# A change to a kernel

A Trainium2 kernel in raw Bass. Each change is traced through the code before it is run; then its result is given, and at the end why.

## The inputs

From the reference program:

~~~python
kernel_name = 'mk_seq_preln_d1_jaxref_r4_4a358e'
~~~

The reference program's inputs, by name, type and shape:

~~~text
L0_attn_x: float32 [32, 512, 256]
L0_attn_attn_norm_w: float32 [1, 256]
L0_attn_ffn_norm_w: float32 [1, 256]
L0_attn_Wq: float32 [1, 256, 256]
L0_attn_Wk: float32 [1, 256, 64]
L0_attn_Wv: float32 [1, 256, 64]
L0_attn_Wo: float32 [1, 256, 256]
L0_attn_Wg: float32 [1, 256, 688]
L0_attn_Wu: float32 [1, 256, 688]
L0_attn_Wd: float32 [1, 688, 256]
L0_attn_m_norm_w: float32 [3, 256]
L0_attn_Win: float32 [3, 256, 512]
L0_attn_conv_w: float32 [3, 256, 4]
L0_attn_conv_b: float32 [3, 256]
L0_attn_Wx: float32 [3, 256, 288]
L0_attn_A_log: float32 [3, 256, 16]
L0_attn_Dp: float32 [3, 256]
L0_attn_Wout: float32 [3, 256, 256]
L0_ffn_Wg: float32 [8, 256]
L0_ffn_ln_scale: float32 [8, 256]
L0_ffn_ln_bias: float32 [8, 256]
L0_ffn_W1: float32 [8, 256, 64]
L0_ffn_b1: float32 [8, 64]
L0_ffn_W2: float32 [8, 64, 256]
L0_ffn_b2: float32 [8, 256]
~~~

## The kernel

This version passes the check below. Parts that the changes do not touch are left out, as marked.

~~~python
from contextlib import ExitStack
import concourse.bass as bass
from concourse import mybir
F32 = mybir.dt.float32
BF16 = mybir.dt.bfloat16
ALU = mybir.AluOpType
ACT = mybir.ActivationFunctionType
AX = mybir.AxisListType
P = 128
EPS_RMS = 1e-6
EPS_LN = 1e-5
MASKED = -1e30
def layered_block_kernel(nc, x, attn_norm_w, ffn_norm_w, Wq, Wk, Wv, Wo, Wg, Wu, Wd, m_norm_w, Win, conv_w,
                         conv_b, Wx, A_log, Dp, Wout, gate_W, ln_scale, ln_bias, W1, b1, W2, b2, out):
    B, T, D = x.shape
    HF = D // P
    NC = T // P
    NH, HD = 16, D // 16
    NKV = Wk.shape[2] // HD
    NL = Win.shape[0]
    NS = A_log.shape[2]
# ... lines 22 to 25 left out
    NE, _, EH = W1.shape
    ET = NE * EH // P
    G = NS // 2
    SCALE = float(HD) ** -0.5
    PRODUCTS = [(0, 0), (0, 1), (1, 0), (1, 1), (0, 2), (2, 0)]
    KR = len(PRODUCTS) * HD
    ctx = ExitStack()
    with ctx:
        def sb(name, shape, dt=F32):
            return ctx.enter_context(nc.sbuf_tensor(name, shape, dt))
        sems = []
        def sem(name):
            s = ctx.enter_context(nc.semaphore(name))
            sems.append(s)
            return s
        win = sb("win", [P, NL, HF, 2 * D])
        wxd = sb("wxd", [P, NL, HF, D + 2 * NS])
        wxbc = sb("wxbc", [P, NL, HF, 3 * 2 * NS])
        wout = sb("wout", [P, NL, HF, D])
        wq = sb("wq", [P, HF, D])
        wk = sb("wk", [P, HF, P])
        wv = sb("wv", [P, HF, NKV * HD])
        wo = sb("wo", [P, NKV // 2, D])
        wg = sb("wg", [P, HF, FF])
        wu = sb("wu", [P, HF, FF])
        wd = sb("wd", [P, FT, D])
        w1 = sb("w1", [P, HF, NE * EH])
        w2 = sb("w2", [P, ET, D])
        b2r = sb("b2r", [NE, D])
# ... lines 55 to 61 left out
        aneg = sb("aneg", [P, NL, HF, NS])
# ... lines 63 to 66 left out
        identb = sb("identb", [P, P], BF16)
        mean_w = sb("mean_w", [P, P])
        maskq = sb("maskq", [P, P], BF16)
        maskk = sb("maskk", [P, P], BF16)
        selbc = sb("selbc", [P, 2 * NS, P], BF16)
        sele = sb("sele", [NE, NE * EH], BF16)
        rank_w = sb("rank_w", [P, NC, NE])
        epsc = sb("epsc", [P, 3])
        res = sb("res", [P, HF, T])
        tA = sb("tA", [P, HF, T])
        tB = sb("tB", [P, HF, T])
        rs = sb("rs", [P, T])
        xbp = sb("xbp", [P, HF, KC - 1 + T])
        delta = xbp[:, :, KC - 1:KC - 1 + T]
        sz = sb("sz", [P, HF, T])
        xc = sb("xc", [P, HF, T])
        bcs = sb("bcs", [P, T], BF16)
        bcr = rs[0:4 * NS, :]
# ... lines 85 to 90 stand in the diff
        lg = sb("lg", [P, NC, NE])
        lmx = sb("lmx", [P, NC, 1])
        oh = sb("oh", [P, NC, NE])
        oht = sz[0:NE, 0, :]
        ohtb = sz[:, 1, :].bitcast(BF16)[0:NE, 0:T]
        hres = sb("hres", [P, HF, T])
        hA = sb("hA", [P, HF, T])
        xio = hA[:].rearrange("p h t -> p (h t)").rearrange("p (c d) -> p c d", c=NC)
        hxn = sb("hxn", [P, HF, T])
        x0h = hxn
        hrs = sb("hrs", [P, T])
        parts = sb("parts", [P, 3, HF + 1, T], BF16)
        of = parts[:].rearrange("p a h t -> p (a h t)").bitcast(F32)[:, 0:NKV * T].rearrange(
            "p (g t) -> p g t", g=NKV)
        qst = sb("qst", [P, NH, T], BF16)
        kst = sb("kst", [P, NKV, T], BF16)
        vp = sb("vp", [P, NC, NKV, 2 * HD])
        side = sb("side", [P, 2])
        prob = sb("prob", [P, 4 * (2 * T - P)])
        rest = prob[:, 0:3 * T].rearrange("p (h t) -> p h t", t=T)
        hms = prob[:, 0:T]
        mx = sb("mx", [P, NC, NH])
        negm = parts[0:NH, 0, 0, :]
# ... lines 114 to 119 stand in the diff
        def gate_tile(m):
            return gb[:, m, :]
        hb = ctx.enter_context(nc.psum_tensor("hb", [P, 3, T], F32))
        bb = ctx.enter_context(nc.psum_tensor("bb", [P, 2, T], F32))
        cbk = ctx.enter_context(nc.psum_tensor("cbk", [P, T], F32))
        yb = ctx.enter_context(nc.psum_tensor("yb", [P, 2, T], F32))
        half = lambda v: v.rearrange("(h p) -> p h", p=P)
        s_load = sem("s_load")
        e_store = sem("e_store")
        s_b1 = sem("s_b1")
        s_ae = sem("s_ae")
        s_dve0 = sem("s_dve0")
        s_pool0 = sem("s_pool0")
        loads = [
            (win[:], Win.rearrange("l (h p) n -> p l h n", p=P)),
            (wxd[:], Wx.rearrange("l (h p) n -> p l h n", p=P)),
            (wout[:], Wout.rearrange("l (h p) n -> p l h n", p=P)),
            (wq[:], Wq[0].rearrange("(h p) n -> p h n", p=P)),
# ... lines 138 to 150 left out
        for h in range(HF):
            rows = slice(h * P, h * P + P)
            loads += [
                (w1[:, h, :].rearrange("p (e n) -> p e n", e=NE), W1[:, rows, :].rearrange("e p n -> p e n")),
                (gwt[:, h, :], gate_W[:, rows].rearrange("e p -> p e")),
                (lns[:, h, :], ln_scale[:, rows].rearrange("e p -> p e")),
                (lnb[:, h, :], ln_bias[:, rows].rearrange("e p -> p e")),
                (mnw[:, :, h], m_norm_w[:, rows].rearrange("l p -> p l")),
                (cw[:, :, h, :], conv_w[:, rows, :].rearrange("l p k -> p l k")),
                (cb[:, :, h], conv_b[:, rows].rearrange("l p -> p l")),
                (dp[:, :, h], Dp[:, rows].rearrange("l p -> p l")),
                (aneg[:, :, h, :], A_log[:, rows, :].rearrange("l p n -> p l n")),
            ]
        for j in range(4):
            for e in range(2):
                row = 32 * j + e * HD
                loads.append((wo[row:row + HD], Wo[0].rearrange("(b e j i) n -> e j i b n", e=2, j=4, i=HD)[e, j]))
        with nc.Block() as block:
            @block.sync
            def _(sp):
                for dst, src in loads:
                    with nc.allow_non_contiguous_dma(reason="small columns, once"):
                        sp.dma_start(dst, src).then_inc(s_load, 16)
            @block.gpsimd
            def _(pool):
# ... lines 176 to 183 left out
                for t in (ident, identb, maskq, maskk, selbc, sele):
# ... lines 185 to 189 left out
                for part in range(3):
                    select(selbc[:], 1.0, ALU.not_equal, -2 * NS * part, [[-1, 2 * NS], [0, P]], 1)
                select(sele[:].rearrange("e (a n) -> e a n", a=NE), 1.0, ALU.not_equal, 0,
                       [[-1, NE], [0, EH]], 1)
                link(pool.memset(mean_w[:], 1.0 / D))
# ... lines 195 to 199 left out
            def _(pe):
                pe.wait_ge(s_load, 16 * len(loads))
                for m in range(ET):
                    for h in range(HF):
                        last = pe.matmul(cbk[:, m * NE:(m + 1) * NE], w1[:, h, m * P:(m + 1) * P],
# ... lines 205 to 207 left out
            def _(dve):
# ... lines 209 to 221 left out
                dve.memset(bcs[:], 0.0).then_inc(e_store, 16)
                dve.memset(qst[KR:P].bitcast(F32), 0.0)
                link(dve.memset(kst[KR:P].bitcast(F32), 0.0))
                dve.memset(kst[KR:KR + 1, :, :], 1.0)
                dve.wait_ge(s_pool0, 8)
                for e in range(2):
                    dve.tensor_reduce(side[:, e:e + 1], ident[:].rearrange("p (j e i) -> p e j i", e=2, i=HD)[:, e],
# ... lines 229 to 236 left out
                for k in range(3):
                    dve.tensor_copy(wxbc[:, :, :, k * 2 * NS:(k + 1) * 2 * NS], wxd[:, :, :, D:D + 2 * NS])
# ... lines 239 to 241 left out
                for m in range(ET):
                    for a in range(P // EH):
                        rows = slice(a * EH, (a + 1) * EH)
                        e = m * (P // EH) + a
                        dve.tensor_tensor(b1c[rows, m:m + 1], b1c[rows, m:m + 1],
                                          cbk[rows, m * NE + e:m * NE + e + 1], ALU.add)
# ... lines 248 to 252 left out
        t_own = sem("t_own")
# ... lines 254 to 256 left out
        t_ln = sem("t_ln")
        t_rs = sem("t_rs")
        t_cen = sem("t_cen")
        t_xn = sem("t_xn")
        t_xb = sem("t_xb")
        t_z = sem("t_z")
        t_xbp = sem("t_xbp")
        t_zc = sem("t_zc")
        t_zs = sem("t_zs")
        t_conv = sem("t_conv")
        t_xc = sem("t_xc")
        t_bc = sem("t_bc")
        t_dl = sem("t_dl")
        t_split = sem("t_split")
        t_vr = sem("t_vr")
        t_abs = sem("t_abs")
        t_delta = sem("t_delta")
# ... lines 274 to 281 stand in the diff
        weighed = [sem("weighed0"), sem("weighed1")]
        weighed_last = sem("weighed_last")
        summed = sem("summed")
        t_yg = sem("t_yg")
        t_out = sem("t_out")
        e_x0 = sem("e_x0")
        e_lg = sem("e_lg")
        e_oh = sem("e_oh")
        e_oht = sem("e_oht")
        e_ohc = sem("e_ohc")
        e_hp = sem("e_hp")
        e_mask = sem("e_mask")
        e_gelu = sem("e_gelu")
        e_hm = sem("e_hm")
        e_w2 = sem("e_w2")
        e_fin = sem("e_fin")
        e_ft = sem("e_ft")
# ... lines 299 to 301 left out
        h_x0 = sem("h_x0")
        h_cen = sem("h_cen")
        h_x0w = sem("h_x0w")
# ... lines 305 to 314 left out
        h_lo2 = sem("h_lo2")
        h_qkw = sem("h_qkw")
        h_qks = sem("h_qks")
# ... lines 318 to 322 left out
        h_nm = sem("h_nm")
        h_nmw = sem("h_nmw")
        h_nms = sem("h_nms")
# ... lines 326 to 343 left out
        EXPN = [len(b) for b in EXPB]
        NB = 3
        def exp_unit(s):
            return sum(EXPN) * (s // NC) + sum(EXPN[0:s % NC])
        PL = 2 * G + 4
        POINTS = NL * PL + 10
        ATTEND = [(s, part) for s in range(NH) for part in range(2 if s % NC < 2 else 1)]
        HEAD = ([("load",), ("centre",), ("var",), ("scale",), ("norm",)]
                + [("q", j) for j in range(3)] + [("qk",), ("mid",), ("v",)]
                + [("max", h) for h in range(NH)] + [("maxrow",)]
                + [("attend", s, part) for s, part in ATTEND] + [("last",)]
                + [("wo", j) for j in range(HF)] + [("fms",), ("fnorm",)]
                + [("gate", m) for m in range(FT)] + [("silu",)] + [("up", m) for m in range(FT)]
                + [("down", m) for m in range(FT)])
        PLACE = [0, 1, 2, 3, 5, 6, 7, 8, 9, 10, 11, 15, 16, 16, 17, 18, 21, 22, 22, 22, 24, 24, 24, 24,
                 24, 24, 24, 24, 26, 28, 29, 30, 30, 31, 32, 32, 34, 35, 36, 38, 39, 39, 41, 44, 45, 45, 45, 47,
                 50, 51, 52, 53, 53, 55, 55, 57, 58, 58, 59, 59, 60, 62, 62, 63, 64, 64, 65, 68, 68, 68, 69, 69,
# ... lines 361 to 366 stand in the diff
            do_h, do_t = head is not None, tail is not None
            def beside(point, steps):
                if do_h:
                    for name, *which in BESIDE[point]:
# ... lines 371 to 397 stand in the diff
                    sp.wait_ge(weighed_last, NL)
                    sp.dma_start(x0t[:].rearrange("p h t -> p (h t)"),
                                 x0_dram[bass.ds(tail, 1)].rearrange("b p t -> (b p) t")).then_inc(e_x0, 16)
                    sp.wait_ge(e_fc, 2)
                    sp.sem_clear(e_store)
                    sp.dma_start(out[bass.ds(tail, 1)].rearrange("b (c p) d -> p (b c) d", p=P),
                                 state[0][:].rearrange("p h n t -> p (h n t)")[:, 0:NC * D]
                                 .rearrange("p (c d) -> p c d", c=NC)).then_inc(e_store, 16)
            def pe_program(pe):
                def project(dst, w, src, cols, n=P, stop=True):
                    for h in range(HF):
                        last = pe.matmul(dst, w[:, h, cols:cols + n], src[:, h, :], start=(h == 0),
                                         stop=(h == HF - 1))
                    return last
                def stat(dst, src):
                    for h in range(HF):
                        last = pe.matmul(dst, mean_w[:], src[:, h, :], start=(h == 0), stop=(h == HF - 1))
                    return last
                def both(w, src, ready, l, done):
                    for h in range(HF):
                        pe.wait_ge(ready, HF * l + h + 1)
                        for j in range(HF):
                            last = pe.matmul(bb[:, j, :], w[:, h, j * P:(j + 1) * P], src[:, h, :],
                                             start=(h == 0), stop=(h == HF - 1))
                            if h == HF - 1:
                                last.then_inc(done, 1)
                def pre(l):
                    wl = win[:, l]
                    for j in range(HF):
                        pe.wait_ge(t_res, HF * l + j + 1)
                        pe.matmul(bb[:, j, :], wl[:, 0, j * P:(j + 1) * P], res[:, 0, :], start=True, stop=False)
                        pe.wait_ge(t_sq, HF * l + j + 1)
                        last = pe.matmul(yb[:, 0, :], mean_w[:], tA[:, j, :], start=(j == 0), stop=(j == HF - 1))
                    last.then_inc(t_stat, 1)
                    for j in range(HF):
# ... lines 433 to 438 stand in the diff
                    for h in range(HF):
                        pe.wait_ge(t_xc, HF * l + h + 1)
                        for j in range(HF):
                            last = pe.matmul(bb[:, j, :], wxd[:, l, h, j * P:(j + 1) * P], xc[:, h, :],
                                             start=(h == 0), stop=(h == HF - 1))
                            if h == HF - 1:
                                last.then_inc(t_dl, 1)
                        if h == 0:
                            pe.wait_ge(t_zc, HF * l + 1)
                        last = pe.matmul(cbk[0:3 * 2 * NS, :], wxbc[:, l, h, :], xc[:, h, :], start=(h == 0),
                                         stop=(h == HF - 1))
                    last.then_inc(t_bc, 1)
                def spread_b(l, g):
                    k = G * l + g
                    if g == 0:
                        pe.wait_ge(t_split, l + 1)
                        pe.wait_ge(t_delta, HF * (l + 1))
                    for j in range(2):
                        if g > 0:
# ... lines 458 to 468 stand in the diff
                    pe.matmul(yb[:, 0, :], ident[:], state[k % 3][:, 0, 0, :], start=(g == 0), stop=(g == G - 1))
                    if g < G - 1:
                        pe.wait_ge(weighed[1], (G - 1) * l + g + 1)
                    else:
                        pe.wait_ge(weighed_last, l + 1)
                    for j in range(2):
                        last = pe.matmul(yb[:, 1, :], ident[:], state[k % 3][:, 1, j, :],
                                         start=(g == 0 and j == 0), stop=(g == G - 1 and j == 1))
                    last.then_inc(summed, 1)
                def post(l):
                    both(wout[:, l], tA, t_yg, l, t_out)
                def experts_norm():
                    pe.wait_ge(t_res, HF * (NL + 1) + 1)
                    stat(yb[:, 0, :], x0t).then_inc(t_stat, 1)
                    beside(PL * NL, steps)
                    pe.wait_ge(t_sq, HF * NL + 1)
                    stat(yb[:, 1, :], tA).then_inc(t_stat, 1)
                    pe.wait_ge(t_cen, 1)
                    for c in range(NC):
                        for h in range(HF):
                            last = pe.matmul(cbk[:, c * NE:(c + 1) * NE], tB[:, h, c * P:(c + 1) * P],
# ... lines 490 to 492 left out
                def experts():
                    beside(PL * NL + 2, steps)
                    pe.wait_ge(e_oh, 1)
                    for c in range(NC):
                        last = pe.transpose(cbk[0:NE, c * P:(c + 1) * P], oh[:, c, :], ident[:])
# ... lines 498 to 521 left out
                    for b in range(2):
                        for c in range(2):
                            for h in range(HF):
                                last = pe.transpose(yb[:, b, c * D + h * P:c * D + h * P + P],
                                                    tA[:, h, (2 * b + c) * P:(2 * b + c + 1) * P], ident[:])
                        last.then_inc(e_ft, 1)
                def h_load():
                    pe.wait_ge(h_x, 16)
                    for h in range(HF):
                        for c in range(NC):
                            last = pe.transpose(hb[:, h, c * P:(c + 1) * P], xio[:, c, h * P:(h + 1) * P],
                                                ident[:])
                    last.then_inc(h_tr, 1)
                def h_mean():
                    pe.wait_ge(h_x0, 1)
                    stat(hb[:, 2, :], x0h).then_inc(h_stat, 1)
# ... lines 538 to 546 left out
                def h_values():
                    pe.wait_ge(h_lo2, 1)
# ... lines 549 to 553 left out
                def h_max(h):
                    if h == 0:
                        pe.wait_ge(h_vp, 1)
                        pe.wait_ge(h_qks, 32 * len(PRODUCTS))
                    for b in range(NB):
                        if h > 0:
                            pe.wait_ge(h_mx, NB * (h - 1) + b + 1)
                        for col, c in MAXB[b]:
                            n = (c + 1) * P
                            pe.matmul(hb[:, b, col:col + n], qst[0:KR, h, c * P:n], kst[0:KR, h // 4, 0:n],
# ... lines 564 to 572 left out
                def h_attend(s, part):
                    a, c = divmod(s, NC)
                    n = T - c * P
                    if s == 0:
                        pe.wait_ge(h_nms, 16)
                    for b, heads in list(enumerate(EXPB[c]))[2 * part:2 * part + 2]:
# ... lines 579 to 581 left out
                        for i, j in enumerate(heads):
                            pe.matmul(hb[:, w % 2, i * n:(i + 1) * n], kst[:, a, c * P:(c + 1) * P],
                                      qst[:, 4 * a + j, c * P:T], start=True, stop=False)
# ... lines 585 to 600 left out
                def h_attn_out(j):
                    pe.wait_ge(h_on, NKV)
                    for a in range(0, NKV, 2):
                        last = pe.matmul(hb[:, j, :], wo[:, a // 2, j * P:(j + 1) * P], of[:, a, :],
                                         start=(a == 0), stop=(a == NKV - 2))
# ... lines 606 to 618 left out
                    project(hb[0:n, m % 3, :], wu, hxn, m * P, n).then_inc(h_u, 1)
                def h_ffn_down(m):
                    n = P if m < FT - 1 else FR
                    if m == 0:
                        pe.wait_ge(h_h, FT)
                    for j in range(HF):
                        last = pe.matmul(hb[:, j, :], wd[0:n, m, j * P:(j + 1) * P], gate_tile(m)[0:n],
                                         start=(m == 0), stop=(m == FT - 1))
                    if m == FT - 1:
                        last.then_inc(h_wd, 1)
                steps = {"load": h_load, "centre": h_mean, "var": lambda: h_norm(1, 0),
                         "q": h_qk, "v": h_values, "max": h_max, "maxrow": h_maxrow, "attend": h_attend,
                         "last": lambda: h_weigh(NH - 1), "wo": h_attn_out, "fms": lambda: h_norm(2, 2),
                         "gate": h_ffn_gate, "up": h_ffn_up, "down": h_ffn_down}
                if do_t:
                    for l in range(NL):
                        pre(l)
                        beside(PL * l + 1, steps)
# ... lines 637 to 653 stand in the diff
                        post(l)
                    experts_norm()
                    experts()
                else:
                    for point in range(POINTS):
                        beside(point, steps)
            def act_program(act):
                def exp_and_log():
                    act.preload_act_table_set("natural_log_exp_and_others")
                def root(dst, src, eps, ln, rs_sem, n):
                    act.activation(dst, src, ACT.Ln, bias=epsc[:, eps:eps + 1]).then_inc(ln, 1)
                    act.wait_ge(ln, n)
                    act.activation(dst, dst, ACT.Exp, scale=-0.5).then_inc(rs_sem, 1)
                def pre(l):
                    for h in range(HF):
                        act.wait_ge(t_res, HF * l + h + 1)
                        act.activation(tA[:, h, :], res[:, h, :], ACT.Square).then_inc(t_sq, 1)
                    act.wait_ge(t_stat, l + 1)
# ... lines 672 to 674 left out
                    for h, z in enumerate((cbk[:], yb[:, 1, :])):
                        act.wait_ge(t_z, HF * l + h + 1)
                        act.activation(sz[:, h, :], z, ACT.Copy).then_inc(t_zc, 1)
# ... lines 678 to 682 left out
                def softplus(l):
                    for h in range(HF):
                        act.wait_ge(t_dl, HF * l + h + 1)
                        act.activation(tA[:, h, :], bb[:, h, :], ACT.Abs).then_inc(t_abs, 1)
                    for h in range(HF):
                        act.wait_ge(t_abs, 3 * HF * l + h + 1)
                        act.activation(tA[:, h, :], tA[:, h, :], ACT.Exp, scale=-1.0).then_inc(t_abs, 1)
                    for h in range(HF):
                        act.wait_ge(t_abs, 3 * HF * l + HF + h + 1)
                        act.activation(tA[:, h, :], tA[:, h, :], ACT.Ln, bias=epsc[:, 2:3]).then_inc(t_abs, 1)
                def decays(l, g, h):
                    k = G * l + g
                    if g == 0:
                        act.wait_ge(t_delta, HF * l + h + 1)
                    elif k >= 2:
                        act.wait_ge(scanned, scans(k - 2))
                    for j in range(2):
# ... lines 700 to 712 stand in the diff
                    act.activation(tA[:], tB[:], ACT.Square).then_inc(t_sq, 1)
                    act.wait_ge(t_stat, NL + 2)
                    root(rs[:], yb[:, 1, :], 1, t_ln, t_rs, NL + 1)
                    beside(PL * NL + 1, steps)
                    act.wait_ge(t_vr, 2)
                    root(ers, ers, 1, t_ln, t_rs, NL + 2)
                def experts():
                    beside(PL * NL + 2, steps)
                    act.wait_ge(e_oht, 1)
                    act.activation(oht, cbk[0:NE, :], ACT.Copy)
                    act.activation(ohtb, cbk[0:NE, :], ACT.Copy).then_inc(e_ohc, 1)
                    beside(PL * NL + 3, steps)
                    for m in range(ET):
                        act.wait_ge(e_hp, m + 1)
                        act.activation(hid[:, m // 2, m % 2, :], bb[:, m % 2, :], ACT.Gelu,
                                       bias=b1c[:, m:m + 1]).then_inc(e_gelu, 1)
                        beside(PL * NL + 4 + m, steps)
# ... lines 730 to 733 left out
                    for b in range(2):
                        act.wait_ge(e_ft, b + 1)
                        act.activation(fin[:, b * 2 * D:(b + 1) * 2 * D], yb[:, b, :], ACT.Copy
                                       ).then_inc(e_fc, 1)
                def h_load():
                    act.wait_ge(h_tr, 1)
                    act.activation(x0h[:], hb[:, 0:2, :], ACT.Copy).then_inc(h_x0, 1)
                def h_square(src):
                    act.wait_ge(h_x0w, 16)
# ... lines 743 to 752 left out
                def h_first():
                    act.wait_ge(h_q, 1)
                    act.activation(parts[:, 0], hb[:], ACT.Copy).then_inc(h_hi, 1)
                def h_mid_():
                    act.wait_ge(h_lo1, 1)
                    act.activation(parts[:, 1], rest, ACT.Copy).then_inc(h_mid, 1)
                def h_values():
                    act.wait_ge(h_v, 1)
                    for e in range(2):
                        last = act.activation(vp[:, :, e::2, e * HD:(e + 1) * HD], hb[:, 0, 0:NC * 64].rearrange(
                            "p (c g j) -> p c g j", c=NC, g=NKV)[:, :, e::2, :], ACT.Copy)
                    last.then_inc(h_vp, 1)
                def h_negmax():
                    act.wait_ge(h_mt, 1)
                    act.activation(negm, hb[0:NH, 0, :], ACT.Copy, scale=-1.0).then_inc(h_nm, 1)
                def h_probs(s, part):
# ... lines 769 to 773 left out
                    for b, heads in list(enumerate(EXPB[c]))[2 * part:2 * part + 2]:
# ... lines 775 to 782 left out
                def h_take(a):
                    act.wait_ge(h_pv, NC * (a + 1))
                    act.activation(of[:, a, :], hb[:, 2, :], ACT.Copy).then_inc(h_ot, 1)
# ... lines 786 to 790 left out
                def h_last():
                    h_take(NKV - 1)
                    h_inv(NKV - 1)
                def h_fms():
                    act.wait_ge(h_r2, HF)
                    h_square(hres[:])
                def h_gate(m):
                    n = P if m < FT - 1 else FR
                    act.wait_ge(h_g, m + 1)
                    act.activation(gate_tile(m)[0:n], hb[0:n, m % 3, :], ACT.Copy).then_inc(h_gc, 1)
                def h_silu():
                    act.wait_ge(h_gc, FT)
                    act.activation(gb[:, 0:FT - 1], gb[:, 0:FT - 1], ACT.Silu)
                    act.activation(gb[0:FR, FT - 1], gb[0:FR, FT - 1], ACT.Silu).then_inc(h_si, 1)
                    exp_and_log()
                steps = {"load": h_load, "var": h_var, "scale": lambda: h_root(1, 0, 1),
                         "norm": h_root_ms, "qk": h_first, "mid": h_mid_, "v": h_values,
                         "maxrow": h_negmax, "attend": h_probs, "last": h_last, "fms": h_fms,
                         "fnorm": lambda: h_root(2, 2, 0), "gate": h_gate, "silu": h_silu}
                exp_and_log()
                if do_t:
# ... lines 812 to 830 stand in the diff
                    experts()
                else:
                    for point in range(POINTS):
                        beside(point, steps)
            def dve_program(dve):
                own = [0]
                def link(ins):
                    own[0] += 1
                    ins.then_inc(t_own, 1)
                    dve.wait_ge(t_own, own[0])
                def over_halves(v, n=HF):
                    return v.rearrange("p (a t) -> p a t", a=1).broadcast_to([P, n, T])
                def take():
                    for h in range(HF):
                        dve.tensor_copy(res[:, h, :], hres[:, h, :]).then_inc(t_res, 1)
                def pre(l):
                    dve.wait_ge(t_rs, l + 1)
                    for h in range(HF):
                        dve.wait_ge(t_xb, HF * l + h + 1)
                        dve.tensor_tensor(xbp[:, h, KC - 1:KC - 1 + T], bb[:, h, :], rs[:], ALU.mult
                                          ).then_inc(t_xbp, 1)
                    beside(PL * l, steps)
                def conv(l):
                    for h in range(HF):
                        dve.wait_ge(t_xbp, HF * l + h + 1)
                        last = dve.tensor_scalar(tA[:, h, :], xbp[:, h, 0:T], cw[:, l, h, 0:1],
                                                 cb[:, l, h:h + 1], ALU.mult, ALU.add)
                        for k in range(1, KC):
                            link(last)
                            last = dve.scalar_tensor_tensor(out=tA[:, h, :], in0=xbp[:, h, k:k + T],
                                                            scalar=cw[:, l, h, k:k + 1], in1=tA[:, h, :],
# ... lines 862 to 868 stand in the diff
                    link(dve.tensor_copy(bcs[0:4 * NS, :], bcr))
                    dve.tensor_tensor(bcs[0:2 * NS, :], bcr[0:2 * NS, :], bcs[0:2 * NS, :],
                                      ALU.subtract).then_inc(t_split, 1)
                    for h in range(HF):
                        dve.wait_ge(t_abs, 3 * HF * l + 2 * HF + h + 1)
                        dve.scalar_tensor_tensor(out=delta[:, h, :], in0=bb[:, h, :], scalar=0.0,
                                                 in1=tA[:, h, :], op0=ALU.max, op1=ALU.add
                                                 ).then_inc(t_delta, 1)
                    for h in range(HF):
                        dve.wait_ge(t_delta, HF * l + h + 1)
                        dve.tensor_tensor(tB[:, h, :], delta[:, h, :], xc[:, h, :], ALU.mult
                                          ).then_inc(t_u, 1)
                def first(l):
                    k = G * l
                    if l == 0:
                        dve.wait_ge(e_store, 16)
                    if k >= 3:
# ... lines 886 to 901 left out
                        dve.tensor_tensor_scan(flat, decay[k % 2][:, h].rearrange("p n t -> p (n t)"), flat,
                                               0.0, ALU.mult, ALU.add).then_inc(scanned, 1)
                def enter(l, g):
                    k = G * l + g
                    if k >= 3:
                        dve.wait_ge(summed, k - 2)
                    for j in range(2):
                        dve.wait_ge(b_ready, 2 * k + j + 1)
                        dve.tensor_tensor(state[k % 3][:, :, j, :], tB[:], over_halves(bb[:, j, :]),
                                          ALU.mult).then_inc(b_used, 1)
                def scan(l, g):
                    k = G * l + g
                    dve.wait_ge(b_used, 2 * k + 2)
                    dve.wait_ge(decay_ready, HF * (k + 1))
                    flat = state[k % 3][:].rearrange("p h n t -> p (h n t)")
                    dve.tensor_tensor_scan(flat, decay[k % 2][:].rearrange("p h n t -> p (h n t)"), flat, 0.0,
                                           ALU.mult, ALU.add).then_inc(scanned, 1)
# ... lines 919 to 925 stand in the diff
                    dve.wait_ge(summed, G * (l + 1))
                    beside(PL * l + 3 + 2 * G, steps)
                    for h in range(HF):
                        link(dve.scalar_tensor_tensor(out=tA[:, h, :], in0=xc[:, h, :],
                                                      scalar=dp[:, l, h:h + 1], in1=yb[:, h, :],
                                                      op0=ALU.mult, op1=ALU.add))
                        dve.tensor_tensor(tA[:, h, :], tA[:, h, :], sz[:, h, :], ALU.mult).then_inc(t_yg, 1)
                    for h in range(HF):
                        dve.wait_ge(t_out, HF * l + h + 1)
                        dve.tensor_tensor(res[:, h, :], res[:, h, :], bb[:, h, :], ALU.add).then_inc(t_res, 1)
                def experts_norm():
                    dve.wait_ge(e_x0, 16)
                    dve.wait_ge(t_res, HF * (NL + 1))
                    dve.tensor_tensor(x0t[:], x0t[:], res[:], ALU.add).then_inc(t_res, 1)
                    dve.wait_ge(t_stat, NL + 1)
                    dve.wait_ge(t_res, HF * (NL + 1) + 1)
                    dve.tensor_tensor(tB[:], x0t[:], over_halves(yb[:, 0, :]), ALU.subtract
# ... lines 943 to 951 left out
                def experts_pick():
                    beside(PL * NL + 1, steps)
                    dve.wait_ge(e_lg, 1)
                    link(dve.tensor_copy(lg[:], cbk[:, 0:NC * NE].rearrange("p (c e) -> p c e", c=NC)))
                    link(dve.tensor_reduce(lmx[:], lg[:], AX.X, ALU.max))
                    link(dve.tensor_tensor(lg[:], lg[:], lmx[:].broadcast_to([P, NC, NE]), ALU.is_ge))
                    link(dve.tensor_tensor(lg[:], lg[:], rank_w[:], ALU.mult))
                    link(dve.tensor_reduce(lmx[:], lg[:], AX.X, ALU.max))
                    dve.tensor_tensor(oh[:], lg[:], lmx[:].broadcast_to([P, NC, NE]), ALU.is_equal
# ... lines 961 to 978 left out
                def h_centre():
                    dve.wait_ge(h_stat, 1)
                    dve.tensor_tensor(hA[:], x0h[:], over_halves(hb[:, 2, :]), ALU.subtract).then_inc(h_cen, 1)
# ... lines 982 to 992 left out
                def h_rest():
                    dve.wait_ge(h_hi, 1)
                    dve.tensor_tensor(rest, hb[:], parts[:, 0], ALU.subtract).then_inc(h_lo1, 1)
                def h_third():
                    dve.wait_ge(h_mid, 1)
                    dve.tensor_tensor(parts[:, 2], rest, parts[:, 1], ALU.subtract).then_inc(h_lo2, 1)
# ... lines 999 to 1005 left out
                def h_sums(a):
# ... lines 1007 to 1009 left out
                    dve.stream_shuffle(hrs[:], of[:, a, :], [(1 - a % 2) * HD + i % HD for i in range(32)]).then_inc(h_rw, 1)
# ... lines 1011 to 1026 left out
                def h_last():
                    h_sums(NKV - 1)
                    h_normalise(NKV - 1)
# ... lines 1030 to 1049 left out
                if do_t:
                    take()
                    for l in range(NL):
# ... lines 1053 to 1057 left out
                        for g in range(G):
# ... lines 1059 to 1062 left out
                            if g == G - 1:
                                weigh_last(l)
                            if g < G - 1:
                                enter(l, g + 1)
                            beside(PL * l + 3 + 2 * g, steps)
                            beside(PL * l + 4 + 2 * g, steps)
                        post(l)
                    experts_norm()
                    experts_pick()
                    experts()
                else:
                    for point in range(POINTS):
                        beside(point, steps)
            def pool_program(pool):
                for l in range(NL):
                    pool.wait_ge(t_rs, l + 1)
                    for h in range(HF):
                        pool.wait_ge(t_zc, HF * l + h + 1)
# ... lines 1081 to 1087 stand in the diff
                        pool.wait_ge(p_own, k + 1)
                        pool.tensor_tensor(v[:, 0, :], v[:, 0, :], v[:, 1, :], ALU.add
                                           ).then_inc(weighed[0], 1)
                        if g < G - 1:
                            if g == 0:
                                pool.wait_ge(scanned, scans(k))
                            v = state[k % 3][:, 1]
                            pool.tensor_tensor(v, v, cs[k % 2][:], ALU.mult).then_inc(weighed[1], 1)
            with nc.Block() as block:
                block.sync(sp_program)
                block.tensor(pe_program)
                block.scalar(act_program)
                block.vector(dve_program)
                if do_t:
                    block.gpsimd(pool_program)
        turn_sems = sems[setup_sems:]
        def clear():
            engines = (nc.sync, nc.tensor, nc.scalar, nc.vector, nc.gpsimd)
            for n, s in enumerate(turn_sems):
# ... lines 1107 to 1120 left out
def kernel(**inputs):
# ... lines 1122 to 1127 left out
    for name in _INS:
        a = _np.ascontiguousarray(inputs[name])
        arrays[f"in_{name}_dram"] = a
        args.append(nc.dram_tensor(f"in_{name}_dram", a.shape, _mybir.dt.from_np(a.dtype), kind="ExternalInput").ap())
    shape = inputs["L0_attn_x"].shape
    args.append(nc.dram_tensor("out_0_dram", shape, _mybir.dt.float32, kind="ExternalOutput").ap())
# ... lines 1134 to 1136 left out
~~~

## The check

Each version is built for the chip and then run in the instruction-level simulator with its race detector on. The run must end, and the outputs must be finite and agree with the reference within bounds. A version can fail by a data race, a semaphore race, a deadlock, NaN or inf, wrong values, a read of memory that it has not written, or a refusal by the build. The simulator fills memory that was never written with NaN and refuses most reads of bytes that still belong to an earlier tile. The race detector takes semaphore waits and drains, with what follows from them, as order. Queue order serves between TensorE's matmuls and transposes, except in the row-tile case below; on another engine it does not order a compute instruction's write after an earlier compute instruction's read, whatever the distance. It also counts as data races, when nothing orders them, two engines on one PSUM bank and 32-partition quadrant, reads included; two matmuls from different row tiles of one tiling mode into one bank and quadrant; and two Pool instructions in which different Q7 cores both read or both write the same 16 partitions, the cores being counted from each operand's start partition. A wait on an engine's compute instruction covers its earlier compute instructions. Most reads of SBUF or PSUM bytes last written under another tensor's name are refused, padding included.

## Change 1, to the kernel above

~~~diff
--- before.py
+++ after.py
@@ -85,6 +85,7 @@
         decay = [sb(f"decay{k}", [P, HF, 2, T]) for k in range(2)]
         state = [sb(f"state{k}", [P, HF, 2, T]) for k in range(3)]
         cs = [sb(f"cs{k}", [P, 2, T]) for k in range(2)]
+        crow = sb("crow", [2 * NS, T])
         hid = decay[0]
         x0t = cs[0]
         ers = xc[:, 0, :]
@@ -114,6 +115,7 @@
         qk_dram = nc.dram_tensor("qk_parts", [3, (HF + 1) * P, T], BF16).ap()
         x0_dram = nc.dram_tensor("x_by_feature", [B, P, HF * T], F32).ap()
         nm_dram = nc.dram_tensor("neg_max", [NH, T], BF16).ap()
+        c_dram = nc.dram_tensor("c_rows", [NL, G, 2 * T], F32).ap()
         gb = prob[:, 0:FT * T].rearrange("p (m t) -> p m t", t=T)
         def prob_of(s):
             return prob[:, 4 * T:] if s % 2 else prob[:, 0:4 * T]
@@ -274,8 +276,9 @@
         t_u = sem("t_u")
         b_ready = sem("b_ready")
         b_used = sem("b_used")
-        c_ready = sem("c_ready")
-        c_copied = sem("c_copied")
+        c_row = sem("c_row")
+        c_kept = sem("c_kept")
+        c_spread = [sem("c_spread0"), sem("c_spread1")]
         decay_ready = sem("decay_ready")
         scanned = sem("scanned")
         p_own = sem("p_own")
@@ -361,6 +364,7 @@
                  69, 69, 69, 69]
         assert len(PLACE) == len(HEAD) and list(PLACE) == sorted(PLACE)
         BESIDE = [[w for w, p in zip(HEAD, PLACE) if p == point] for point in range(POINTS)]
+        HEAD_IO = [(1, 3), (2, 11), (3, 25)]
         def scans(k):
             return k + 1 + k // G + 1
         def turn(head, tail):
@@ -371,27 +375,58 @@
                         if name in steps:
                             steps[name](*which)
             def sp_program(sp):
-                if do_h:
-                    sp.dma_start(xio, x[bass.ds(head, 1)].rearrange("b (c p) d -> p (b c) d", p=P)
+                def keep_c(l):
+                    sp.wait_ge(c_row, l + 1)
+                    sp.dma_start(c_dram[l].rearrange("g (j t) -> (g j) t", j=2), crow[NS:2 * NS, :]
+                                 ).then_inc(c_kept, 16)
+                    sp.wait_ge(c_kept, 16 * (l + 1))
+                def spread_c(l, g):
+                    k = G * l + g
+                    if k >= 2:
+                        sp.wait_ge(weighed[0], k - 1)
+                        if (k - 2) % G < G - 1:
+                            sp.wait_ge(weighed[1], (G - 1) * ((k - 2) // G) + (k - 2) % G + 1)
+                        else:
+                            sp.wait_ge(weighed_last, (k - 2) // G + 1)
+                    sp.dma_start(cs[k % 2][:].rearrange("p j t -> p (j t)"),
+                                 c_dram[l, g:g + 1, :].broadcast_to([P, 2 * T])).then_inc(c_spread[k % 2], 16)
+                def head_io(step):
+                    if do_h and step == 0:
+                        sp.dma_start(xio, x[bass.ds(head, 1)].rearrange("b (c p) d -> p (b c) d", p=P)
                                  ).then_inc(h_x, 16)
-                    sp.wait_ge(h_x0, 1)
-                    sp.dma_start(x0_dram[bass.ds(head, 1)].rearrange("b p t -> (b p) t"),
-                                 x0h[:].rearrange("p h t -> p (h t)")).then_inc(h_x0w, 16)
-                    sp.wait_ge(h_x0w, 16)
-                    sp.wait_ge(h_lo2, 1)
-                    sp.dma_start(qk_dram.rearrange("a (h p) t -> p a h t", p=P), parts[:]).then_inc(h_qkw, 16)
-                    sp.wait_ge(h_qkw, 16)
-                    for n, (kpart, qpart) in enumerate(PRODUCTS):
-                        rows = slice(n * HD, (n + 1) * HD)
-                        sp.dma_start(qst[rows], qk_dram[qpart, 0:D].rearrange("(h j) t -> j h t", j=HD)
-                                     ).then_inc(h_qks, 16)
-                        sp.dma_start(kst[rows], qk_dram[kpart, D:D + NKV * HD].rearrange(
-                            "(h j) t -> j h t", j=HD)).then_inc(h_qks, 16)
-                    sp.wait_ge(h_nm, 1)
-                    sp.dma_start(nm_dram, negm).then_inc(h_nmw, 16)
-                    sp.wait_ge(h_nmw, 16)
-                    sp.dma_start(qst[KR:KR + 1].rearrange("o h t -> o (h t)"),
-                                 nm_dram.rearrange("(o h) t -> o (h t)", o=1)).then_inc(h_nms, 16)
+                    if do_h and step == 1:
+                        sp.wait_ge(h_x0, 1)
+                        sp.dma_start(x0_dram[bass.ds(head, 1)].rearrange("b p t -> (b p) t"),
+                                     x0h[:].rearrange("p h t -> p (h t)")).then_inc(h_x0w, 16)
+                        sp.wait_ge(h_x0w, 16)
+                    if do_h and step == 2:
+                        sp.wait_ge(h_lo2, 1)
+                        sp.dma_start(qk_dram.rearrange("a (h p) t -> p a h t", p=P), parts[:]).then_inc(h_qkw, 16)
+                        sp.wait_ge(h_qkw, 16)
+                        for n, (kpart, qpart) in enumerate(PRODUCTS):
+                            rows = slice(n * HD, (n + 1) * HD)
+                            sp.dma_start(qst[rows], qk_dram[qpart, 0:D].rearrange("(h j) t -> j h t", j=HD)
+                                         ).then_inc(h_qks, 16)
+                            sp.dma_start(kst[rows], qk_dram[kpart, D:D + NKV * HD].rearrange(
+                                "(h j) t -> j h t", j=HD)).then_inc(h_qks, 16)
+                    if do_h and step == 3:
+                        sp.wait_ge(h_nm, 1)
+                        sp.dma_start(nm_dram, negm).then_inc(h_nmw, 16)
+                        sp.wait_ge(h_nmw, 16)
+                        sp.dma_start(qst[KR:KR + 1].rearrange("o h t -> o (h t)"),
+                                     nm_dram.rearrange("(o h) t -> o (h t)", o=1)).then_inc(h_nms, 16)
+                head_io(0)
+                if do_t:
+                    for l in range(NL):
+                        keep_c(l)
+                        for g in range(G):
+                            spread_c(l, g)
+                            for step, point in HEAD_IO:
+                                if PL * l + 3 + 2 * g <= point < PL * l + 5 + 2 * g:
+                                    head_io(step)
+                else:
+                    for step in range(1, 4):
+                        head_io(step)
                 if do_t:
                     sp.wait_ge(weighed[0], G * NL)
                     sp.wait_ge(weighed[1], (G - 1) * NL)
@@ -433,6 +468,8 @@
                         pe.matmul(bb[:, j, :], wl[:, 1, j * P:(j + 1) * P], res[:, 1, :], start=False, stop=True
                                   ).then_inc(t_xb, 1)
                     beside(PL * l, steps)
+                    if l > 0:
+                        pe.wait_ge(c_row, l)
                     project(cbk[:], wl, res, 2 * P).then_inc(t_z, 1)
                     project(yb[:, 1, :], wl, res, 3 * P).then_inc(t_z, 1)
                 def pre_x(l):
@@ -458,11 +495,6 @@
                             pe.wait_ge(b_used, 2 * (k - 1) + j + 1)
                         pe.matmul(bb[:, j, :], selbc[:, 2 * g + j, :], bcs[:], start=True, stop=True
                                   ).then_inc(b_ready, 1)
-                def spread_c(l, g, j):
-                    n = 2 * g + j
-                    if n > 0:
-                        pe.wait_ge(c_copied, 2 * G * l + n)
-                    pe.matmul(cbk[:], selbc[:, NS + n, :], bcs[:], start=True, stop=True).then_inc(c_ready, 1)
                 def sum_states(l, g):
                     k = G * l + g
                     pe.wait_ge(weighed[0], k + 1)
@@ -637,17 +669,12 @@
                         pre_x(l)
                         beside(PL * l + 2, steps)
                         spread_b(l, 0)
-                        for j in range(2):
-                            spread_c(l, 0, j)
                         for g in range(G):
                             if g < G - 1:
                                 spread_b(l, g + 1)
-                                spread_c(l, g + 1, 0)
                             beside(PL * l + 3 + 2 * g, steps)
                             if g > 0:
                                 sum_states(l, g - 1)
-                            if g < G - 1:
-                                spread_c(l, g + 1, 1)
                             beside(PL * l + 4 + 2 * g, steps)
                         sum_states(l, G - 1)
                         beside(PL * l + 3 + 2 * G, steps)
@@ -700,13 +727,11 @@
                         last = act.activation(decay[k % 2][:, h, j, 1:T], delta[:, h, 1:T], ACT.Exp,
                                               scale=aneg[:, l, h, 2 * g + j:2 * g + j + 1])
                     last.then_inc(decay_ready, 1)
-                def copy_c(l, g, j):
-                    k = G * l + g
-                    if g >= 2:
-                        act.wait_ge(weighed[0], k - 1)
-                        act.wait_ge(weighed[1], (G - 1) * l + g - 1)
-                    act.wait_ge(c_ready, 2 * k + j + 1)
-                    act.activation(cs[k % 2][:, j, :], cbk[:], ACT.Copy).then_inc(c_copied, 1)
+                def keep_c(l):
+                    act.wait_ge(t_bc, l + 1)
+                    if l > 0:
+                        act.wait_ge(c_kept, 16 * l)
+                    act.activation(crow[:], cbk[0:2 * NS, :], ACT.Copy).then_inc(c_row, 1)
                 def experts_norm():
                     beside(PL * NL, steps)
                     act.wait_ge(t_cen, 1)
@@ -812,19 +837,17 @@
                     for l in range(NL):
                         pre(l)
                         beside(PL * l + 1, steps)
+                        keep_c(l)
                         softplus(l)
                         beside(PL * l + 2, steps)
                         for h in range(HF):
                             decays(l, 0, h)
-                            copy_c(l, 0, h)
                         for g in range(G):
                             if g < G - 1:
                                 decays(l, g + 1, 0)
                             beside(PL * l + 3 + 2 * g, steps)
                             if g < G - 1:
-                                copy_c(l, g + 1, 0)
                                 decays(l, g + 1, 1)
-                                copy_c(l, g + 1, 1)
                             beside(PL * l + 4 + 2 * g, steps)
                         beside(PL * l + 3 + 2 * G, steps)
                     experts_norm()
@@ -862,7 +885,7 @@
                                                             op0=ALU.mult, op1=ALU.add)
                         last.then_inc(t_conv, 1)
                 def split(l):
-                    dve.wait_ge(t_bc, l + 1)
+                    dve.wait_ge(c_row, l + 1)
                     dve.wait_ge(t_zs, HF * (l + 1))
                     link(dve.tensor_copy(bcs[0:6 * NS, :], cbk[0:6 * NS, :]))
                     link(dve.tensor_tensor(bcr, cbk[0:4 * NS, :], bcs[0:4 * NS, :], ALU.subtract))
@@ -919,7 +942,7 @@
                 def weigh_last(l):
                     k = G * l + G - 1
                     dve.wait_ge(scanned, scans(k))
-                    dve.wait_ge(c_copied, 2 * k + 2)
+                    dve.wait_ge(c_spread[k % 2], 16 * (k // 2 + 1))
                     v = state[k % 3][:, 1]
                     dve.tensor_tensor(v, v, cs[k % 2][:], ALU.mult).then_inc(weighed_last, 1)
                 def post(l):
@@ -1081,7 +1104,7 @@
                         pool.tensor_tensor(sz[:, h, :], sz[:, h, :], rs[:], ALU.mult).then_inc(t_zs, 1)
                     for g in range(G):
                         k = G * l + g
-                        pool.wait_ge(c_copied, 2 * k + 2)
+                        pool.wait_ge(c_spread[k % 2], 16 * (k // 2 + 1))
                         pool.wait_ge(scanned, scans(k) - (1 if g == 0 else 0))
                         v = state[k % 3][:, 0]
                         pool.tensor_tensor(v, v, cs[k % 2][:], ALU.mult).then_inc(p_own, 1)
~~~

### Trace

1. Diff in order.
 - Adds `crow` [2*NS, T] in SBUF, 4T bytes per partition.
 - Adds `c_dram` [NL, G, 2T].
 - Replaces semaphores `c_ready`, `c_copied` by `c_row`, `c_kept`, `c_spread[0..1]`.
 - Adds `HEAD_IO`.
 - SP program: the head DMAs become `head_io(0..3)`, interleaved with `keep_c` and `spread_c`, which fill `cs[k%2]` by broadcast DMA.
 - PE: a `c_row` wait in `pre`; its `spread_c` into `cbk` is gone.
 - ACT: `copy_c` is replaced by `keep_c` (`cbk` to `crow`).
 - DVE: `split` waits `c_row` instead of `t_bc`; `weigh_last` waits `c_spread`.
 - Pool: waits `c_spread`.

2. Sizes. `KR = 6*HD` with a [P, T] PSUM bank, `rest = prob[:, 0:3*T]` and the PLACE list (76 entries ending at 69) fit HF=2, T=512, NC=4, NS=16, G=8, NL=3, PL=20, POINTS=70, FT=6. HEAD then counts 5+3+3+16+1+24+1+2+2+6+1+6+6 = 76, which agrees.

3. Do the right values arrive? `wxbc` holds columns D:D+32 three times, so `cbk` rows 0..15 are B and 16..31 are C. `crow[:]` takes rows 0..31 and the DMA sends `crow[NS:2*NS]`, 16 rows of 512, to `"g (j t) -> (g j) t"`, so row 2g+j lands at [l, g, jT:]. `cs[k % 2]` viewed as p (j t) reads `c_dram[l, g:g+1, :]`, so j=0,1 gets state 2g+j, the same index as the removed `selbc[:, NS + n, :]`. Values are fp32 and no longer go through three bf16 parts. Both DMA sides are 1024 elements by 128 partitions; a source may repeat, by the Trainium skill's DMA page. No PSUM operand reaches a DMA.

4. Is the DRAM round trip ordered? SP waits `c_row >= l+1`, issues, then `sp.wait_ge(c_kept, 16 * (l + 1))` before any spread. The Trainium skill's DMA page says a dependent DMA needs the earlier one's full completion count on the issuer; that wait supplies it. ACT rewrites `crow` at l=1 after `c_kept >= 16`, at l=2 after 32. `c_kept` cannot pass 16l there, since the next DMA needs the next `c_row`. The reuse is closed.

5. `cs` reuse. k=0,1: no wait, first writes of the turn. k=2: `weighed[0] >= 1`, `weighed[1] >= 1`, state 0 weighed by Pool in both halves. k=8: kk=6, weighed[0] 7, weighed[1] 7. k=9: kk=7, `weighed[0] >= 8` and `weighed_last >= 1`, which covers DVE's read of `cs[1]`. k=10: kk=8, weighed[0] 9, weighed[1] 7*1+0+1=8. k=23: kk=21, weighed[0] 22, weighed[1] 14+5+1=20. All match the increments.

6. Can two DMAs share a count of `c_spread`? The consumers wait 16*(k//2+1): k=0 16, k=7 64, k=23 192. DMA k+2 is issued only after `weighed` of k, whose instructions follow Pool's wait. For k=7 DVE's own wait on 64 precedes `weighed_last`, which SP needs for k=9. So one DMA per semaphore is in flight and no other increment can meet the wait.

7. `x0t = cs[0]`. The tail load waits `weighed[0]` 24, `weighed[1]` 21, `weighed_last` 3; Pool's waits put every spread DMA before it. No overlap with k=22.

8. The `cbk` bank. PE writes it in `pre` (z), ACT copies to `sz`, `pre_x` waits `t_zc >= HF*l+1`. After `t_bc`, ACT reads rows 0..31 and increments `c_row`; DVE's `split` waits `c_row`, so ACT and DVE never share quadrant 0, and `t_bc` is carried through `c_row`. The next PE write, `pre(l+1)`, follows `spread_b`'s `t_split >= l+1`, issued after all DVE reads, and `c_row` again. Experts' writes come after `t_split` 3 in the same way.

9. What went with `copy_c` and PE's `spread_c`? `yb[:, 1, :]`: ACT's z copy, then Pool `t_zc`, `weighed`, PE's sum: still ordered. `bcs`: PE's remaining reads raise `b_ready`, which `enter` waits on before a later `split`. `decay[k%2]` keeps the `scanned` and `t_delta` waits; `rs` read by Pool is closed by `t_zs` in `split`. Nothing else hung on `c_copied`.

10. Does the SP order deadlock? `HEAD_IO` ranges: point 3 is l=0,g=0; point 11 is l=0,g=4; point 25 is l=1,g=1, each hit exactly once. Step 1: ACT's `h_square` at point 2 waits `h_x0w`; SP needs only `c_row` 1, which ACT's `keep_c(0)` gives before softplus and point 2, and `h_x0` from point 0. It proceeds.

11. Step 2: SP has issued k=4 (`weighed` of k=2), then waits `h_lo2`, made at point 10, end of g=3. DVE there has done `enter(0,4)`, needing `summed >= 2`; PE there has summed k=2, needing only spreads 0..2. No engine needs k=5 yet. PE needs `h_qks` 192 at point 15, g=6, after this. Step 3: `h_nm` comes from maxrow, entry 27, point 24 (l=1,g=0); SP is at spread k=9, needing layer 0 finished. PE waits `h_nms` at entry 28, point 26. The sum before it needs spread 8, already issued. No cycle. Without a tail, steps 1..3 run straight through.

12. Source buffers of the later head DMAs: `x0h` is held by ACT's `h_x0w` wait; `parts` is reused by `negm` and `of` only after max, which waited `h_qks` and so `h_qkw`.

13. Space. In bytes per partition: listed weights to `wo` 33280; `wg`, `wu` about 11000; `wd` 6144; with ET=4, `w1`, `w2`, `b2r` 9216; constants about 11500; `res`..`bcs` 27672; decay, state, cs 49152; `hres`..`hrs` 14336; `parts` 9216; `qst` 16384; `kst` 4096; `vp` 2048; `prob` 14336; small ones about 1000. That is about 209400, plus 2048 gives about 211400, against 212992 (the skill's approximate 208 KiB). It fits narrowly; a few small declarations and FF are left out.

14. Weighing. The riskiest new access is the broadcast DMA into `cs[k % 2]`, closed by the `weighed` and `weighed_last` waits on one side and by `c_spread[k % 2], 16 * (k // 2 + 1)` on the other. Bank, DRAM and SP order close as well. The remaining doubt is the tight SBUF total. The forecast is a pass.

Verdict before the run: it passes the check (chance of passing: 86 in 100).

### Result

The version passed the check. It also gave the right result on a Trainium2 chip.

## Why change 1 passed

A near version failed with a data race:

~~~text
PsumBankConflict: PSUM bank conflict (core 0): DVE READ(cbk) and the earlier Activation READ(cbk) both use PSUM bank 5, partitions 0-31, and nothing orders them: the earlier instruction is Activation instruction #90 and engine DVE is only synchronized with Activation instructions through #88.
Prior Instruction I-2341 : ACT Activation wait:S[t_bc]>=1 out=[dt.float32@crow_set:[[512, 32], [1, 512]]] in=[dt.float32@cbk_set:[[512, 32], [1, 512]], 0, 1, 0] func=ActivationFunctionType.Copy  update:S[c_row]++1
Current Instruction I-2790 : DVE TensorCopy wait:S[t_zs]>=2 out=[dt.bfloat16@bcs_set:[[512, 96], [1, 512]]] in=[dt.float32@cbk_set:[[512, 96], [1, 512]]]  update:S[t_own]++1
~~~

From that version to this one:

~~~diff
--- before.py
+++ after.py
@@ -279,5 +279,5 @@
         c_row = sem("c_row")
         c_kept = sem("c_kept")
-        c_copied = sem("c_copied")
+        c_spread = [sem("c_spread0"), sem("c_spread1")]
         decay_ready = sem("decay_ready")
         scanned = sem("scanned")
@@ -390,5 +390,5 @@
                             sp.wait_ge(weighed_last, (k - 2) // G + 1)
                     sp.dma_start(cs[k % 2][:].rearrange("p j t -> p (j t)"),
-                                 c_dram[l, g:g + 1, :].broadcast_to([P, 2 * T])).then_inc(c_copied, 16)
+                                 c_dram[l, g:g + 1, :].broadcast_to([P, 2 * T])).then_inc(c_spread[k % 2], 16)
                 def head_io(step):
                     if do_h and step == 0:
@@ -886,5 +886,5 @@
                         last.then_inc(t_conv, 1)
                 def split(l):
-                    dve.wait_ge(t_bc, l + 1)
+                    dve.wait_ge(c_row, l + 1)
                     dve.wait_ge(t_zs, HF * (l + 1))
                     link(dve.tensor_copy(bcs[0:6 * NS, :], cbk[0:6 * NS, :]))
@@ -943,5 +943,5 @@
                     k = G * l + G - 1
                     dve.wait_ge(scanned, scans(k))
-                    dve.wait_ge(c_copied, 16 * (k + 1))
+                    dve.wait_ge(c_spread[k % 2], 16 * (k // 2 + 1))
                     v = state[k % 3][:, 1]
                     dve.tensor_tensor(v, v, cs[k % 2][:], ALU.mult).then_inc(weighed_last, 1)
@@ -1105,5 +1105,5 @@
                     for g in range(G):
                         k = G * l + g
-                        pool.wait_ge(c_copied, 16 * (k + 1))
+                        pool.wait_ge(c_spread[k % 2], 16 * (k // 2 + 1))
                         pool.wait_ge(scanned, scans(k) - (1 if g == 0 else 0))
                         v = state[k % 3][:, 0]
~~~

The place easiest to break is bank `cbk` after the B/C matmul. ACT's new `act.activation(crow[:], cbk[0:2 * NS, :], ACT.Copy)` and DVE's `dve.tensor_copy(bcs[0:6 * NS, :], cbk[0:6 * NS, :])` both read partitions 0-31. In `split`, `dve.wait_ge(c_row, l + 1)` starts DVE only after ACT's copy is complete, and since ACT waited on `t_bc`, the matmul is covered too.

The near version kept `dve.wait_ge(t_bc, l + 1)`. Both engines were then released by one PE increment. The message names that pair, I-2341 and I-2790, in bank 5: DVE was synchronized with ACT only through #88, and the copy is #90. Before the change ACT's C copies waited on `c_ready`, from matmuls that followed PE's wait on `t_split`, so they came after DVE's reads.

The deciding rule is in the checker's statement and the message: two engines on one bank and quadrant, reads included. The Trainium skill's PSUM page agrees and measured ScalarE-read with VectorE-read colliding on trn2.

The split into `c_spread[k % 2]` closes another risk. On one shared count, the spreads for k and k+1 can be in flight together, and completions of one can fill the other's count. The near run stopped before showing this, so it is not run.

The trace in hindsight. Step 8 decided it: `c_row` keeps ACT and DVE off quadrant 0 together, exactly what the near version lacked. Step 6 closes the other differing lines, with counts 16, 64 and 192 for k=0, 7 and 23. Recounted and right: 76 HEAD and PLACE entries, 70 points, the waits for k=2, 8, 9, 10 and 23, points 11, 24, 25 and 26, and `h_qks` 192. Step 13 rested on left-out declarations and a guessed FF; the pass settles that the kernel fits. The message confirms T=512 and NS=16. Step 14 ranked the broadcast DMA as riskiest, while the near version failed first at the bank that step 8 had closed.

To carry over. When a change adds a second engine's read of a PSUM bank, check that the engines reading the same quadrant are ordered with each other and not merely both after the matmul. When DMAs to two slots overlap and a wait is for one of them alone, not for the total of both, check that each slot has its own semaphore.
